# A change to a kernel

A Trainium2 kernel in raw Bass. Each change is traced through the code before it is run; then its result is given, and at the end why.

## The inputs

From the reference program:

~~~python
kernel_name = 'mk_hybrid_d1_jaxref_r4_552f83'
~~~

The reference program's inputs, by name, type and shape:

~~~text
L0_attn_a_x: float32 [16, 1024, 256]
L0_attn_a_Wq: float32 [256, 1024]
L0_attn_a_Wk: float32 [256, 256]
L0_attn_a_Wv: float32 [256, 256]
L0_attn_a_Wconv: float32 [1536, 4]
L0_attn_a_Wa: float32 [256, 16]
L0_attn_a_Walpha: float32 [256, 16]
L0_attn_a_Wb: float32 [256, 4]
L0_attn_a_A_log: float32 [16]
L0_attn_a_dt_bias: float32 [16]
L0_attn_a_norm_w: float32 [64]
L0_attn_a_Wo: float32 [1024, 256]
L0_attn_b_W_in: float32 [1024, 256]
L0_attn_b_conv_w: float32 [512, 1, 4]
L0_attn_b_conv_b: float32 [512]
L0_attn_b_W_B: float32 [64, 512]
L0_attn_b_W_C: float32 [512, 64]
L0_attn_b_D_param: float32 [512]
L0_attn_b_W_out: float32 [256, 512]
L0_attn_b_ln_gamma: float32 [256]
L0_attn_b_ln_beta: float32 [256]
L0_ffn_W_r: float32 [256, 256]
L0_ffn_W_k: float32 [256, 256]
L0_ffn_W_v: float32 [256, 256]
L0_ffn_mu_r: float32 [256]
L0_ffn_mu_k: float32 [256]
~~~

## The kernel

This version passes the check below. Parts that the changes do not touch are left out, as marked.

~~~python
from contextlib import ExitStack
import concourse.bass as bass
from concourse import mybir
F32 = mybir.dt.float32
BF16 = mybir.dt.bfloat16
ALU = mybir.AluOpType
ACT = mybir.ActivationFunctionType
AX_X = mybir.AxisListType.X
P = 128
BATCH, T, D = 16, 1024, 256
HQ, HKV, DH = 16, 4, 64
BT = 256
CT = 64
NJ = BT // P
NC = BT // CT
NBLK = BATCH * T // BT
BPS = T // BT
DK = D // P
NPAIR = HKV // 2
REP = HQ // HKV
NT = NPAIR * REP
# ... lines 22 to 29 left out
class Stage:
    def __init__(self, sem, per, step=1):
        self.sem, self.per, self.step = sem, per, step
    def at(self, n, k):
# ... lines 34 to 47 stand in the diff
    ctx = ExitStack()
    with ctx:
        def sb(name, shape, dt=F32):
            return ctx.enter_context(nc.sbuf_tensor(name, shape, dt))
        def stage(name, per, step=1):
            return Stage(ctx.enter_context(nc.semaphore(name)), per, step)
# ... lines 54 to 70 left out
        gam = sb("gam", [P, D])
        bet3 = sb("bet3", [P, D])
        norm_w = sb("norm_w", [P, 1])
# ... lines 74 to 80 stand in the diff
        head_mean = sb("head_mean", [P, NT, HQ])
        decay = sb("decay", [STATE, 1])
        no_halo = sb("no_halo", [P, QKV, KW - 1])
# ... lines 84 to 86 left out
        xres = sb("xres", [P, 2, NJ, D])
        xn1 = sb("xn1", [P, NJ, D])
        xn = sb("xn", [P, NJ, D])
# ... lines 90 to 115 left out
        g3 = sb("g3", [96, BT], BF16)
        sc3 = sb("sc3", [96, BT], BF16)
        gcol = sb("gcol", [P, NT, NC])
        wlast = sb("wlast", [P, NT, NC])
        expG = sb("expG", [P, NT, BT])
        M = sb("M", [P, NT, BT])
        sq = expG
        Pb = sb("Pb", [P, 3, NT, CT])
        x1 = sb("x1", [P, NT, CT])
        x2 = sb("x2", [P, NT, CT])
# ... lines 126 to 136 left out
        r_t = sb("r_t", [P, NJ * D])
        kr = sb("kr", [P, DK, BT])
# ... lines 139 to 147 left out
        z3 = f_out
# ... lines 149 to 151 left out
        w_ready = stage("w_ready", 0)
# ... lines 153 to 155 left out
        LNS = {1: 0, 2: 1, 3: 2, 4: 3, 5: 4}
# ... lines 157 to 167 left out
        k_root = stage("k_norm_root", 1)
        k_log = stage("k_norm_log", 1)
# ... lines 170 to 177 stand in the diff
        x1_scaled = stage("x1_scaled", NC)
        x2_scaled = stage("x2_scaled", NC)
# ... lines 180 to 187 left out
        f_sq = {i: stage(f"ffn{i}_squared", 1) for i in (2, 4)}
        f_res = {i: stage(f"ffn{i}_residual", 1) for i in (2, 4)}
# ... lines 190 to 195 left out
        def fill(use, n):
            b, i = USE[use]
            return drained_[b].at(n, i)
        def filled(use, n):
            b, i = USE[use]
            return full[b].at(n, i + 1)
        def drained(use, n):
            b, i = USE[use]
            return drained_[b].at(n, i + 1)
        def full_sem(use):
            return full[USE[use][0]].sem
        def free_sem(use):
            return drained_[USE[use][0]].sem
        def psum(use):
            return bank[USE[use][0]]
# ... lines 211 to 213 left out
        loads = [
            (w_qkv[:], "w_qkv"), (w_gate[:], "w_gate"), (w_beta[:], "w_beta"), (w_o[:], "w_o"), (w_conv[:], "w_conv"),
# ... lines 216 to 225 stand in the diff
            with engine.Fori(1, BATCH) as b:
                for q in range(BPS):
# ... lines 228 to 234 left out
        def _(sp):
            for tile, name in loads:
                sp.dma_start(tile, a[name]).then_inc(w_loaded.sem, 16)
            def load(n, slot):
                sp.wait_ge(*drained("wo", n - 2))
# ... lines 240 to 257 left out
        def _(pe):
# ... lines 259 to 271 left out
                mm.then_inc(full_sem("gate"), 1)
# ... lines 273 to 278 left out
                mm.then_inc(full_sem("bz"), 1)
            def qkv(u, n):
# ... lines 281 to 288 left out
            def kv_transposes(name, src, p, done, n):
                use = (name, p)
                pe.wait_ge(*silu.at(n, done))
                pe.wait_ge(*fill(use, n))
                for c in range(NC):
                    mm = pe.transpose(psum(use)[:, c * P:(c + 1) * P], src[:, p, c, :], ident[:])
                mm.then_inc(full_sem(use), 1)
            def decay_columns(n):
                pe.wait_ge(*g_steps.at(n, 8))
                pe.wait_ge(*fill("gcol", n))
                for c in range(NC):
                    for h, hs in halves:
                        mm = pe.matmul(psum("gcol")[hs, c * NT:(c + 1) * NT], g3[:, c * CT:(c + 1) * CT],
                                       head_cols[:, h * NT:(h + 1) * NT], start=True, stop=True)
                mm.then_inc(full_sem("gcol"), 1)
            def spread(name, src, g, n):
                use = (name, g)
                pe.wait_ge(*fill(use, n))
                for e in range(2):
# ... lines 308 to 313 stand in the diff
                for p in range(NPAIR):
                    mm = pe.matmul(psum(use)[:, p * REP * CT:(p + 1) * REP * CT], kT[:, p, t, :],
                                   src[:, p * REP:(p + 1) * REP, :], start=True, stop=True)
                mm.then_inc(full_sem(use), 1)
            def apply(name, values, Pi, scaled, m, t, n):
                use = (name, t)
                pe.wait_ge(*fill(use, n))
                for p in range(NPAIR):
                    pe.matmul(psum(use)[:, p * REP * CT:(p + 1) * REP * CT], values[:, p, t, :],
# ... lines 323 to 326 left out
                mm.then_inc(full_sem(use), 1)
# ... lines 328 to 332 left out
            def s1(t, n):
                if t == 0:
                    pe.wait_ge(*silu.at(n, NU))
                score("S1", qT[:, :, t * CT:(t + 1) * CT], t, n)
            def a1(t, n):
                pe.wait_ge(*k_normed.at(n, 2))
                pe.wait_ge(*drained(("S1", t), n))
                pe.wait_ge(*q_scaled.at(n, t + 1))
                pe.wait_ge(*h_placed.at(n, t))
                apply("A1", kD, 0, qE, 0, t, n)
            def s2(t, n):
                pe.wait_ge(*drained(("A1", t), n))
                score("S2", x1[:], t, n)
            def a2(t, n):
                pe.wait_ge(*drained(("S2", t), n))
                pe.wait_ge(*x1_scaled.at(n, t + 1))
                apply("A2", kD, 1, x1E, 0, t, n)
            def s3(t, n):
                pe.wait_ge(*drained(("A2", t), n))
                score("S3", x2[:], t, n)
            def o(t, n):
                pe.wait_ge(*drained(("S3", t), n))
                pe.wait_ge(*x2_scaled.at(n, t + 1))
                apply("O", vD, 2, x2E, 1, t, n)
            def new_state(t, n):
                pe.wait_ge(*r_scaled.at(n, t + 1))
                state(0, t, n)
                state(1, t, n)
# ... lines 361 to 367 left out
                    mm.then_inc(full_sem("ms"), 1)
# ... lines 369 to 376 left out
                mm.then_inc(full_sem("wo"), 1)
            def ffn_receptance(L, m):
# ... lines 379 to 386 left out
            def ffn_keys(L, m):
# ... lines 388 to 395 left out
            def ffn_values(L, m):
# ... lines 397 to 404 left out
            def ssm_in(u, m):
# ... lines 406 to 414 left out
            def ssm_b(m):
                pe.wait_ge(*silu3.at(m, 2))
                pe.wait_ge(*fill("bu", m))
                for e in range(NE):
                    mm = pe.matmul(psum("bu")[0:STATE, 0:BT], w_b[:, e, :], uT[:, e, :], start=e == 0, stop=e == NE - 1)
                mm.then_inc(full_sem("bu"), 1)
            def ssm_c(v, m):
                use = ("y", v)
                pe.wait_ge(*scan3.at(m, 1))
                pe.wait_ge(*fill(use, m))
# ... lines 425 to 427 left out
                mm.then_inc(full_sem(use), 1)
            def ssm_out(m):
                pe.wait_ge(*gated3.at(m, 2))
                pe.wait_ge(*fill("out", m))
# ... lines 432 to 434 left out
                                       start=e == 0, stop=e == NE - 1)
                mm.then_inc(full_sem("out"), 1)
# ... lines 437 to 546 stand in the diff
        @block.scalar
        def _(act):
            act.wait_ge(w_loaded.sem, 16 * len(loads))
            act.activation(neg_a[:], neg_a[:], ACT.Exp).then_inc(s_exp_a.sem, 1)
            def copy_out(use, n, dst, func=ACT.Copy, scale=1.0):
                act.wait_ge(*filled(use, n))
                act.activation(dst, psum(use)[:, 0:512], func, scale=scale).then_inc(free_sem(use), 1)
            def gate_exps(n, q):
                act.wait_ge(*drained("gate", n))
# ... lines 556 to 559 left out
                act.wait_ge(*drained("bz", n))
# ... lines 561 to 597 left out
                ins.then_inc(kv_done.sem, 1)
            def exp_spread(g, n):
# ... lines 600 to 608 stand in the diff
                act.wait_ge(*drained(("Hs1", t), n))
                if t >= 1:
                    act.wait_ge(*filled(("O", t - 1), n))
# ... lines 612 to 615 left out
            def o_out(t, n):
                use = ("O", t)
                act.wait_ge(*filled(use, n))
                src, ts = psum(use)[:].rearrange("p (i t) -> p i t", i=NT), slice(t * CT, (t + 1) * CT)
                act.activation(sq[:, :, ts], src, ACT.Square).then_inc(o_sq.sem, 1)
                act.activation(oT[:, :, ts], src, ACT.Copy).then_inc(free_sem(use), 1)
            def o_sqrt(n):
                act.wait_ge(*drained("ms", n))
                act.activation(part[0:HQ, :], part[0:HQ, :], ACT.Sqrt).then_inc(o_root.sem, 1)
            def xf_out(L, m):
                use = ("xt", L)
                act.wait_ge(*filled(use, m))
                act.activation(xfT[:, :, 1:], psum(use)[:].rearrange("p (k t) -> p k t", k=DK), ACT.Copy)\
                   .then_inc(free_sem(use), 1)
            def ffn_in(L, m, q):
                xf_out(L, m)
                kept, s = last_col[:, (2, 4).index(L), :], f_shift[L]
                act.activation(xfT[:, :, 0], kept, ACT.Copy).then_inc(s.sem, 1)
# ... lines 634 to 639 stand in the diff
                act.wait_ge(*halo3.at(m, 1))
                act.activation(raw3[:, 2 * u:2 * u + 2, KW - 1:], psum(use)[:].rearrange("p (e t) -> p e t", e=2), ACT.Copy)
# ... lines 642 to 645 left out
                ins.then_inc(free_sem(use), 1)
            def ssm_gate(u, m):
                copy_out(("in", 2 + u), m, sg[:, 2 * u:2 * u + 2, :].rearrange("p e t -> p (e t)"), ACT.Silu)
            def ssm_silu(u, m):
                act.wait_ge(*conv3.at(m, 6 * u + 6))
                act.activation(uT[:, 2 * u:2 * u + 2, :], y3[:, u], ACT.Silu).then_inc(silu3.sem, 1)
            def ssm_bu(m):
                act.wait_ge(*filled("bu", m))
                act.activation(bu[:], psum("bu")[0:STATE, 0:BT], ACT.Copy, scale=INPUT_FACTOR).then_inc(free_sem("bu"), 1)
            def step(n, q):
# ... lines 656 to 691 stand in the diff
                    silu_out(3, n)
                    raw_out(5, n)
# ... lines 694 to 696 left out
                    act.wait_ge(*drained(("vt", 0), n))
                    act.wait_ge(*drained(("vt", 1), n))
                    stack(1, vD, n)
                    silu_out(5, n)
# ... lines 701 to 743 stand in the diff
            dve.wait_ge(s_exp_a.sem, 1)
            dve.tensor_scalar(neg_a[:], neg_a[:], -1.0, None, ALU.mult).then_inc(w_ready.sem, 1)
            def norm_stats(i, n, src):
                s, L = ln_dve[i], LNS[i]
                for j in range(NJ):
                    dve.bn_stats(ln_stats[:, L, j, :], src[:, j, :]).then_inc(s.sem, 1)
                dve.drain()
                for j in range(NJ):
                    dve.bn_aggr(ln_mv[:, L, j, :], ln_stats[:, L, j, :]).then_inc(s.sem, 1)
                dve.wait_ge(*s.at(n, 2 * NJ))
                dve.tensor_scalar(ln_ve[:, L, :], ln_mv[:, L, :, 1], EPS_LN, None, ALU.add).then_inc(s.sem, 1)
            def norm_apply(i, n, src, dst):
                s, L = ln_dve[i], LNS[i]
                dve.wait_ge(*ln_root[i].at(n, 1))
                for j in range(NJ):
                    dve.tensor_scalar(dst[:, j, :], src[:, j, :], ln_mv[:, L, j, 0:1], ln_rs[:, L, j:j + 1],
                                      ALU.subtract, ALU.mult).then_inc(s.sem, 1)
            def gate_args(n, q):
                dve.wait_ge(*filled("gate", n))
                dve.tensor_scalar(az[:], psum("gate")[0:HQ, 0:BT], dt_bias[:, 0:1], None, ALU.add)
                dve.tensor_scalar(al[:, q % 2], psum("gate")[32:32 + HQ, 0:BT], -1.0, 40.0, ALU.mult, ALU.min)\
                   .then_inc(free_sem("gate"), 1)
                dve.wait_ge(*filled("bz", n))
                dve.tensor_copy(beta_z[:].rearrange("q (p c) -> q p c", p=NPAIR),
                                psum("bz")[:, 0:NC * NPAIR].rearrange("q (c p) -> q p c", c=NC)).then_inc(free_sem("bz"), 1)
# ... lines 769 to 783 left out
            def convolve(u, n):
                dve.wait_ge(*drained(("qkv", u), n))
                taps(conv, 6 * u, n, y[:, u % 2], raw, w_conv, 2 * u)
# ... lines 787 to 797 left out
            def log_decay(n):
# ... lines 799 to 806 left out
            def k_norms(n):
# ... lines 808 to 812 left out
                dve.tensor_scalar(k_nrm[:], k_nr[:], EPS, None, ALU.add).then_inc(k_red.sem, 1)
                dve.wait_ge(*k_red.at(n, 3))
                dve.reciprocal(k_rn[:], k_nrm[:]).then_inc(k_red.sem, 1)
            def v_out(p, n):
                use = ("vt", p)
                dve.wait_ge(*filled(use, n))
                dve.wait_ge(*beta_done.at(n, 2))
                dve.tensor_tensor(vD[:, p], psum(use)[:].rearrange("s (c d) -> s c d", c=NC),
                                  beta[:, p * NC:(p + 1) * NC].unsqueeze(2).broadcast_to([P, NC, P]), ALU.mult)\
                   .then_inc(free_sem(use), 1)
            def decay_cols(n):
                dve.wait_ge(*filled("gcol", n))
                dve.wait_ge(*k_log.at(n, 1))
                src = psum("gcol")[:, 0:NC * NT].rearrange("q (c p i) -> q p i c", c=NC, p=NPAIR)
                lns = k_ln[:].rearrange("q (p c) -> q p c", p=NPAIR).unsqueeze(2).broadcast_to([P, NPAIR, REP, NC])
# ... lines 828 to 835 stand in the diff
                                  psum(use)[:].rearrange("s (f t) -> s f t", t=CT), cols, ALU.subtract)\
                   .then_inc(free_sem(use), 1)
            def weigh(name, i, t, n):
                use = (name, t)
                dve.wait_ge(*filled(use, n))
                dve.tensor_tensor(Pb[:, i], psum(use)[:].rearrange("s (i t) -> s i t", i=NT),
                                  M[:, :, t * CT:(t + 1) * CT], ALU.mult).then_inc(free_sem(use), 1)
            def correct(name, dst, t, n):
                use = (name, t)
                dve.wait_ge(*filled(use, n))
                dve.scalar_tensor_tensor(dst[:], psum(use)[:].rearrange("s (i t) -> s i t", i=NT), -DAMP,
                                         qT[:, :, t * CT:(t + 1) * CT], ALU.mult, ALU.add).then_inc(free_sem(use), 1)
            def add_state(p, t, n, q):
                use = (f"Hs{p}", t)
                dve.wait_ge(*filled(use, n))
# ... lines 851 to 859 left out
                dve.tensor_tensor(part[0:HQ, :], psum("ms")[0:HQ, 0:BT], al[:, q % 2], ALU.add).then_inc(free_sem("ms"), 1)
# ... lines 861 to 873 left out
                dve.tensor_tensor(xres[:, q % 2], psum("wo")[:].rearrange("s (j d) -> s j d", j=NJ), xin[:, q % 2], ALU.add)\
                   .then_inc(free_sem("wo"), 1)
            def ffn_mix(L, m):
                dve.wait_ge(*f_shift[L].at(m, 3))
                for i in range(2):
                    for k in range(DK):
                        dve.scalar_tensor_tensor(mixed[:, i, k, :], diff[:, k, :], mu[:, i, k:k + 1], xfT[:, k, 0:BT],
                                                 ALU.mult, ALU.add).then_inc(f_mix[L].sem, 1)
            def ffn_out(L, m, q):
# ... lines 883 to 888 left out
            def ssm_taps(u, m):
                dve.wait_ge(*drained(("in", u), m))
                taps(conv3, 6 * u, m, y3[:, u], raw3, conv3_w, 2 * u)
            def ssm_scan(m, q):
# ... lines 893 to 901 left out
            def ssm_skip(v, m):
# ... lines 903 to 909 left out
            def ssm_norm_stats(m):
                dve.wait_ge(*filled("out", m))
                dve.tensor_tensor(z3, psum("out")[:].rearrange("p (j d) -> p j d", j=NJ), xn[:], ALU.add)\
                   .then_inc(free_sem("out"), 1)
                dve.wait_ge(*drained("out", m))
                norm_stats(5, m, z3)
            def step(n, q):
                attention, later, last = parts(n)
                m, qm = n - 1, (q - 1) % BPS
                l, ql = n - 2, (q - 2) % BPS
                if attention:
                    dve.wait_ge(*x_loaded[q % 2].at(n, 16 - 8 * (q % 2)))
                    norm_stats(1, n, xin[:, q % 2])
                    norm_apply(1, n, xin[:, q % 2], xn1)
# ... lines 924 to 944 stand in the diff
                if later:
# ... lines 946 to 962 stand in the diff
                if later:
# ... lines 964 to 1038 stand in the diff
        def _(pool):
            for tile in (kT, vT, Hd, Hst, part, g3, sc3, raw, raw3, last_col, h_last, no_halo):
                pool.memset(tile[:], 0.0)
            pool.memset(decay[:], DECAY)
            pool.memset(half_neg[:], -0.5)
            pool.memset(half_pos[:], 0.5).then_inc(w_ready.sem, 1)
            pool.wait_ge(w_loaded.sem, 16 * len(loads))
            pool.wait_ge(*w_ready.at(0, N_READY))
            def rstd(i, n):
                L = LNS[i]
                pool.wait_ge(*ln_dve[i].at(n, 2 * NJ + 1))
                pool.tensor_tensor(ln_rs[:, L, :], ln_ve[:, L, :], half_neg[:, 0:NJ], ALU.pow).then_inc(ln_root[i].sem, 1)
            def k_squares(n):
                pool.wait_ge(*drained(("S3", NC - 1), n - 1))
                for p in range(NPAIR):
                    pool.wait_ge(*drained(("kt", p), n))
                    pool.tensor_tensor(M[:, 2 * p:2 * p + 2, :].rearrange("s a t -> s (a t)"),
                                       kD[:, p].rearrange("s c d -> s (c d)"), kD[:, p].rearrange("s c d -> s (c d)"),
                                       ALU.mult).then_inc(k_sq.sem, 1)
                pool.wait_ge(*k_red.at(n, 2))
                pool.tensor_tensor(k_nr[:], k_ss[:], half_pos[:], ALU.pow).then_inc(k_root.sem, 1)
            def k_normalize(n):
                pool.wait_ge(*k_red.at(n, 4))
# ... lines 1062 to 1072 stand in the diff
                nrm = k_nrm[:].rearrange("s (p c) -> s p c", p=NPAIR).unsqueeze(2).broadcast_to([P, NPAIR, REP, NC])
                pool.tensor_tensor(wlast[:].rearrange("s (p i) c -> s p i c", p=NPAIR), last, nrm, ALU.mult)\
                    .then_inc(w_last.sem, 1)
            def scale_rows(dst, src, t):
                return pool.tensor_tensor(dst[:], src, expG[:, :, t * CT:(t + 1) * CT], ALU.mult)
            def scale_q(t, n):
                if t >= 1:
                    pool.wait_ge(*filled(("A1", t - 1), n))
                scale_rows(qE, qT[:, :, t * CT:(t + 1) * CT], t).then_inc(q_scaled.sem, 1)
            def weigh_kv(t, n):
                if t >= 1:
                    pool.wait_ge(*filled(("Hs1", t - 1), n))
                src = kv[:, :, t].rearrange("s p m d -> s p (m d)").unsqueeze(2).broadcast_to([P, NPAIR, REP, 2 * DH])
                wts = wlast[:, :, t].rearrange("s (p i) -> s p i", p=NPAIR).unsqueeze(3).broadcast_to([P, NPAIR, REP, 2 * DH])
                pool.tensor_tensor(R[:], src, wts, ALU.mult).then_inc(r_scaled.sem, 1)
            def decay_state(t, n):
# ... lines 1089 to 1092 left out
                dec = expG[:, :, (t + 1) * CT - 1:(t + 1) * CT].broadcast_to([P, NT, 2 * DH])
                pool.tensor_tensor(Hst[:], Hst[:], dec, ALU.mult).then_inc(h_decayed.sem, 1)
            def ffn_diff(L, m):
                s = f_shift[L]
# ... lines 1097 to 1105 stand in the diff
                                   ALU.mult).then_inc(gated3.sem, 1)
            def ssm_affine(m, q):
                pool.wait_ge(*ln_dve[5].at(m, 3 * NJ + 1))
                g_ = gam[:].unsqueeze(1).broadcast_to([P, NJ, D])
                b_ = bet3[:].unsqueeze(1).broadcast_to([P, NJ, D])
                pool.tensor_tensor(z3, z3, g_, ALU.mult).then_inc(l3_res.sem, 1)
                pool.wait_ge(*l3_res.at(m, 1))
                pool.tensor_tensor(z3, z3, b_, ALU.add).then_inc(l3_res.sem, 1)
                pool.wait_ge(*l3_res.at(m, 2))
                pool.tensor_tensor(xres[:, q % 2], xres[:, q % 2], z3, ALU.add).then_inc(l3_res.sem, 1)
            def x1_rows(t, n):
                pool.wait_ge(*drained(("A1", t), n))
                if t >= 1:
                    pool.wait_ge(*filled(("A2", t - 1), n))
                scale_rows(x1E, x1[:], t).then_inc(x1_scaled.sem, 1)
            def x2_rows(t, n):
                pool.wait_ge(*drained(("A2", t), n))
                if t >= 1:
                    pool.wait_ge(*filled(("O", t - 1), n))
                scale_rows(x2E, x2[:], t).then_inc(x2_scaled.sem, 1)
            def step(n, q):
                attention, later, last = parts(n)
                m, qm = n - 1, (q - 1) % BPS
                l, ql = n - 2, (q - 2) % BPS
                if attention:
                    rstd(1, n)
                if later:
# ... lines 1133 to 1158 stand in the diff
                    pool.wait_ge(*w_last.at(n, 1))
# ... lines 1160 to 1182 stand in the diff
    return np.ascontiguousarray(np.asarray(w).reshape(n, P, -1).transpose(1, 0, 2))
def _laid_out(i):
# ... lines 1185 to 1194 left out
    gate = np.zeros((D, 48), np.float32)
# ... lines 1196 to 1244 left out
~~~

## The check

Each version is built for the chip and then run in the instruction-level simulator with its race detector on. The run must end, and the outputs must be finite and agree with the reference within bounds. A version can fail by a data race, a semaphore race, a deadlock, NaN or inf, wrong values, a read of memory that it has not written, or a refusal by the build. The simulator fills memory that was never written with NaN and refuses most reads of bytes that still belong to an earlier tile.

## Change 1, to the kernel above

~~~diff
--- before.py
+++ after.py
@@ -34,14 +34,14 @@
         value = (n * self.per + k) * self.step
         return self.sem, max(value, 0) if isinstance(value, int) else value
 BANK_USES = [
-    ["xt1", "bz", ("qkv", 1), ("qkv", 3), ("kt", 1), ("vt", 0), ("qkv", 5), ("gbc", 0), ("gbc", 2)],
-    ["gate", ("qkv", 0), ("qkv", 2), ("kt", 0), ("qkv", 4), ("vt", 1), "gcol", ("gbc", 1), ("gbc", 3)],
+    ["xt1", "bz", ("qkv", 1), ("qkv", 3), ("kt", 1), ("vt", 0), ("qkv", 5), ("gbc", 0), ("mask", 0)],
+    ["gate", ("qkv", 0), ("qkv", 2), ("kt", 0), ("qkv", 4), ("vt", 1), "gcol", ("gbc", 1), ("mask", 1)],
     [("r", 2), ("v", 2), ("in", 0), ("in", 2), "bu", ("y", 1), ("xt", 4), ("k", 4)],
     [("xt", 2), ("k", 2), ("xt", 3), ("in", 1), ("in", 3), ("y", 0), "out", ("r", 4), ("v", 4)],
-    [x for t in range(NC) for x in (("S1", t), ("Hs0", t))] + ["ms"],
-    [x for t in range(NC) for x in (("Hs1", t), ("A2", t))] + [("bc", 0), ("bc", 2)],
-    [x for t in range(NC) for x in (("A1", t), ("S2", t))] + [("bc", 1), ("bc", 3)],
-    [x for t in range(NC) for x in (("S3", t), ("O", t))] + ["wo"],
+    [("gbc", 2), ("mask", 2)] + [x for t in range(NC) for x in (("S1", t), ("Hs0", t))] + ["ms", ("bc", 0)],
+    [x for t in range(NC) for x in (("Hs1", t), ("A2", t))] + [("bc", 1), "wo"],
+    [("gbc", 3), ("mask", 3)] + [x for t in range(NC) for x in (("A1", t), ("S2", t))] + [("bc", 2)],
+    [x for t in range(NC) for x in (("S3", t), ("O", t))] + [("bc", 3)],
 ]
 USE = {use: (b, i) for b, uses in enumerate(BANK_USES) for i, use in enumerate(uses)}
 def hybrid_block_kernel(nc: bass.Bass, a: dict, out: bass.AP):
@@ -74,7 +74,8 @@
         dt_bias = sb("dt_bias", [HQ, 1])
         neg_a = sb("neg_a", [HQ, 1])
         ident = sb("ident", [P, P])
-        causal = sb("causal", [P, CT])
+        ident_b = sb("ident_b", [P, P], BF16)
+        causal = sb("causal", [P, CT], BF16)
         chunk_start = sb("chunk_start", [HQ, BT])
         head_rows = sb("head_rows", [96, NT, P], BF16)
         head_cols = sb("head_cols", [96, HQ], BF16)
@@ -170,8 +171,6 @@
         k_normed = stage("k_normed", 2)
         kv_done = stage("kv_stacked", 2)
         gcol_done = stage("gcol_done", 1)
-        exp_g = stage("exp_g_done", 4)
-        masked = stage("decay_masked", 4)
         exp_m = stage("exp_m_done", 4)
         w_last = stage("w_last_done", 1)
         q_scaled = stage("q_scaled", NC)
@@ -216,10 +215,10 @@
             (f_r[:], "f_r"), (f_k[:], "f_k"), (f_v[:], "f_v"), (mu[:], "mu"), (w_in[:], "w_in"), (w_b[:], "w_b"), (w_c[:], "w_c"),
             (w_out[:], "w_out"), (conv3_w[:], "conv3_w"), (conv3_b[:], "conv3_b"), (d_skip[:], "d_skip"), (gam[:], "gam"),
             (bet3[:], "bet3"), (norm_w[:], "norm_w"), (dt_bias[:], "dt_bias"), (neg_a[:], "a_log"), (ident[:], "ident"),
-            (causal[:], "causal"), (chunk_start[:], "chunk_start"), (M[0:96, :, 0:P], "head_rows"), (M[0:96, 0, P:P + HQ], "head_cols"),
+            (M[:, 1, P:P + CT], "causal"), (chunk_start[:], "chunk_start"), (M[0:96, :, 0:P], "head_rows"), (M[0:96, 0, P:P + HQ], "head_cols"),
             (head_mean[:], "head_mean"),
         ]
-        N_READY = 6
+        N_READY = 8
         def blocks(engine, step):
             for q in range(BPS):
                 step(q, q)
@@ -308,6 +307,11 @@
                     mm = pe.matmul(psum(use)[:, e * BT:(e + 1) * BT], head_rows[:, 2 * g + e, :], src[:],
                                    start=True, stop=True)
                 mm.then_inc(full_sem(use), 1)
+            def add_mask(g, n):
+                use = ("mask", g)
+                pe.wait_ge(*fill(use, n))
+                pe.matmul(psum(use)[:], ident_b[:], causal[:].unsqueeze(1).broadcast_to([P, 512 // CT, CT]),
+                          start=False, stop=True, skip_group_check=True).then_inc(full_sem(use), 1)
             def score(name, src, t, n):
                 use = (name, t)
                 pe.wait_ge(*fill(use, n))
@@ -437,110 +441,117 @@
             def step(n, q):
                 attention, later, last = parts(n)
                 m, l = n - 1, n - 2
+                if later:
+                    a2(NC - 2, m)
+                if last:
+                    ssm_b(l)
                 if attention:
                     transposes("xt1", n, xn1, 1)
                 if later:
-                    a2(NC - 2, m)
+                    a1(NC - 1, m)
+                    s3(NC - 2, m)
+                if last:
+                    ssm_c(0, l)
+                    ssm_c(1, l)
+                if later:
+                    new_state(NC - 1, m)
                 if attention:
                     gates(n)
                 if later:
-                    a1(NC - 1, m)
+                    o(NC - 2, m)
+                    s2(NC - 1, m)
+                if attention:
+                    qkv(0, n)
+                    qkv(1, n)
+                if later:
+                    a2(NC - 1, m)
                 if last:
                     ssm_out(l)
                 if later:
-                    s3(NC - 2, m)
-                    new_state(NC - 1, m)
-                if attention:
-                    qkv(0, n)
-                if later:
-                    s2(NC - 1, m)
-                    o(NC - 2, m)
-                if attention:
-                    qkv(1, n)
-                if later:
-                    a2(NC - 1, m)
                     head_means(0, m)
                     s3(NC - 1, m)
+                if attention:
+                    qkv(2, n)
+                if later:
+                    o(NC - 1, m)
                 if last:
                     transposes(("xt", 4), l, xn, 4)
                 if attention:
-                    qkv(2, n)
-                if later:
-                    o(NC - 1, m)
-                if last:
-                    ffn_receptance(4, l)
-                if attention:
                     qkv(3, n)
-                if last:
-                    ffn_keys(4, l)
-                if attention:
                     kv_transposes("kt", kT, 0, 1, n)
                     kv_transposes("kt", kT, 1, 1, n)
                 if later:
                     head_means(1, m)
+                if last:
+                    ffn_receptance(4, l)
                 if attention:
                     qkv(4, n)
                 if last:
-                    ffn_values(4, l)
+                    ffn_keys(4, l)
                 if attention:
                     kv_transposes("vt", vT, 0, 2, n)
                     kv_transposes("vt", vT, 1, 2, n)
                     qkv(5, n)
+                if last:
+                    ffn_values(4, l)
                 if later:
                     pe.wait_ge(*o_var.at(m, 6))
                     for g in range(4):
                         spread("bc", sc3, g, m)
                 if attention:
                     decay_columns(n)
-                    spread("gbc", g3, 0, n)
+                    for g in range(4):
+                        spread("gbc", g3, g, n)
+                    for g in range(4):
+                        add_mask(g, n)
+                    s1(0, n)
                 if later:
                     attention_out(m)
-                if attention:
-                    for g in range(1, 4):
-                        spread("gbc", g3, g, n)
-                if later:
-                    transposes(("xt", 2), m, xn, 2)
-                    ffn_receptance(2, m)
-                    ffn_keys(2, m)
                     if not attention:
+                        transposes(("xt", 2), m, xn, 2)
+                        ffn_receptance(2, m)
+                        ffn_keys(2, m)
                         ffn_values(2, m)
                         transposes(("xt", 3), m, xn, 3)
                         for u in range(4):
                             ssm_in(u, m)
-                        ssm_b(m)
-                        ssm_c(0, m)
-                        ssm_c(1, m)
                 if not attention:
                     return
-                for t in range(NC - 1):
-                    s1(t, n)
-                    if later and t == 0:
-                        ffn_values(2, m)
-                    if later and t == 1:
-                        ssm_in(2, m)
-                    if t >= 1:
-                        a2(t - 1, n)
-                    if later and t == 2:
-                        ssm_b(m)
-                    a1(t, n)
-                    if later and t == 0:
-                        transposes(("xt", 3), m, xn, 3)
-                    if later and t == 1:
-                        ssm_in(3, m)
-                    if t >= 1:
-                        s3(t - 1, n)
-                    if later and t == 2:
-                        ssm_c(0, m)
-                        ssm_c(1, m)
-                    new_state(t, n)
-                    if t >= 1:
-                        o(t - 1, n)
-                    if later and t == 0:
-                        ssm_in(0, m)
-                    s2(t, n)
-                    if later and t == 0:
-                        ssm_in(1, m)
-                s1(NC - 1, n)
+                a1(0, n)
+                new_state(0, n)
+                s2(0, n)
+                if later:
+                    transposes(("xt", 2), m, xn, 2)
+                s1(1, n)
+                a2(0, n)
+                a1(1, n)
+                s3(0, n)
+                if later:
+                    ffn_receptance(2, m)
+                new_state(1, n)
+                if later:
+                    ffn_keys(2, m)
+                o(0, n)
+                s2(1, n)
+                s1(2, n)
+                if later:
+                    ffn_values(2, m)
+                a2(1, n)
+                a1(2, n)
+                if later:
+                    transposes(("xt", 3), m, xn, 3)
+                s3(1, n)
+                new_state(2, n)
+                if later:
+                    ssm_in(0, m)
+                    ssm_in(1, m)
+                o(1, n)
+                s2(2, n)
+                if later:
+                    ssm_in(2, m)
+                s1(3, n)
+                if later:
+                    ssm_in(3, m)
             pe.wait_ge(*w_ready.at(0, N_READY))
             pe.wait_ge(*(w_loaded.sem, 16 * len(loads)))
             blocks(pe, step)
@@ -600,9 +611,9 @@
                 use = ("gbc", g)
                 act.wait_ge(*filled(use, n))
                 act.activation(expG[:, 2 * g:2 * g + 2, :], psum(use)[:].rearrange("p (e t) -> p e t", e=2), ACT.Exp)\
-                   .then_inc(exp_g.sem, 1)
+                   .then_inc(free_sem(use), 1)
             def exp_mask(g, n):
-                act.wait_ge(*masked.at(n, g + 1))
+                act.wait_ge(*drained(("mask", g), n))
                 act.activation(M[:, 2 * g:2 * g + 2, :], M[:, 2 * g:2 * g + 2, :], ACT.Exp).then_inc(exp_m.sem, 1)
             def place_state(t, n):
                 act.wait_ge(*drained(("Hs0", t), n))
@@ -634,6 +645,11 @@
                 act.wait_ge(*s.at(m, 1))
                 act.wait_ge(*drained(("xt", L), m))
                 act.activation(kept, no_halo[:, 0:DK, 0] if q == BPS - 1 else xfT[:, :, BT], ACT.Copy).then_inc(s.sem, 1)
+            def ffn_act(L, m):
+                copy_out(("r", L), m, r_t[:], ACT.Tanh, 0.5)
+                copy_out(("k", L), m, kr[:].rearrange("p e t -> p (e t)"), ACT.Relu)
+                act.wait_ge(*drained(("k", L), m))
+                act.activation(kr[:], kr[:], ACT.Square).then_inc(f_sq[L].sem, 1)
             def ssm_raw(u, m):
                 use = ("in", u)
                 act.wait_ge(*filled(use, m))
@@ -656,36 +672,36 @@
                 attention, later, last = parts(n)
                 m, qm = n - 1, (q - 1) % BPS
                 l, ql = n - 2, (q - 2) % BPS
+                if last:
+                    ssm_bu(l)
                 if attention:
                     copy_out("xt1", n, xT1[:].rearrange("p k t -> p (k t)"))
                     keep_halo(halo, raw, q, n, conv.at(n, 0))
                     gate_exps(n, q)
+                if later:
+                    o_out(NC - 2, m)
+                if attention:
                     raw_out(0, n)
                 if later:
-                    o_out(NC - 2, m)
                     place_state(NC - 1, m)
                 if attention:
                     raw_out(1, n)
-                if last:
-                    ffn_in(4, l, ql)
-                if attention:
                     silu_out(0, n)
                     raw_out(2, n)
                 if later:
                     o_out(NC - 1, m)
                 if attention:
                     silu_out(1, n)
-                if last:
-                    copy_out(("r", 4), l, r_t[:], ACT.Tanh, 0.5)
-                if attention:
                     raw_out(3, n)
                 if last:
-                    copy_out(("k", 4), l, kr[:].rearrange("p e t -> p (e t)"), ACT.Relu)
+                    ffn_in(4, l, ql)
                 if attention:
                     copy_out(("kt", 0), n, kD[:, 0].rearrange("p c s -> p (c s)"))
                     copy_out(("kt", 1), n, kD[:, 1].rearrange("p c s -> p (c s)"))
                     silu_out(2, n)
                     raw_out(4, n)
+                if last:
+                    ffn_act(4, l)
                 if later:
                     o_sqrt(m)
                 if attention:
@@ -701,43 +717,36 @@
                     log_norms(n)
                     for g in range(4):
                         exp_spread(g, n)
-                if later:
-                    ffn_in(2, m, qm)
-                if attention:
                     for g in range(4):
                         exp_mask(g, n)
-                if later:
-                    copy_out(("r", 2), m, r_t[:], ACT.Tanh, 0.5)
-                    copy_out(("k", 2), m, kr[:].rearrange("p e t -> p (e t)"), ACT.Relu)
+                    place_state(0, n)
+                if later:
+                    ffn_in(2, m, qm)
+                    ffn_act(2, m)
+                if attention:
+                    o_out(0, n)
+                    place_state(1, n)
+                if later:
                     xf_out(3, m)
                     keep_halo(halo3, raw3, qm, m, conv3.at(m, 0))
                     ssm_raw(0, m)
                     ssm_raw(1, m)
-                    if not attention:
-                        ssm_gate(0, m)
-                        ssm_gate(1, m)
-                        ssm_silu(0, m)
-                        ssm_silu(1, m)
-                        ssm_bu(m)
-                if not attention:
-                    return
-                for t in range(NC - 1):
-                    place_state(t, n)
-                    if t >= 1:
-                        o_out(t - 1, n)
-                    if later and t == 0:
-                        ssm_gate(0, m)
-                        ssm_gate(1, m)
-                        ssm_silu(0, m)
-                    if later and t == 1:
-                        ssm_silu(1, m)
-                        ssm_bu(m)
+                if attention:
+                    o_out(1, n)
+                    place_state(2, n)
+                if later:
+                    ssm_gate(0, m)
+                    ssm_gate(1, m)
+                    ssm_silu(0, m)
+                    ssm_silu(1, m)
             act.wait_ge(*w_ready.at(0, N_READY))
             blocks(act, step)
         @block.vector
         def _(dve):
             dve.wait_ge(w_loaded.sem, 16 * len(loads))
             dve.tensor_scalar(w_o[:], w_o[:], norm_w[:, 0:1], None, ALU.mult).then_inc(w_ready.sem, 1)
+            dve.tensor_copy(ident_b[:], ident[:]).then_inc(w_ready.sem, 1)
+            dve.tensor_copy(causal[:], M[:, 1, P:P + CT]).then_inc(w_ready.sem, 1)
             dve.tensor_copy(head_rows[:], M[0:96, :, 0:P]).then_inc(w_ready.sem, 1)
             dve.tensor_copy(head_cols[:], M[0:96, 0, P:P + HQ]).then_inc(w_ready.sem, 1)
             dve.tensor_scalar(f_v[:], f_v[:], 0.5, None, ALU.mult).then_inc(w_ready.sem, 1)
@@ -828,8 +837,8 @@
                 dve.tensor_tensor(gcol[:].rearrange("q (p i) c -> q p i c", p=NPAIR), src, lns, ALU.add)\
                    .then_inc(free_sem("gcol"), 1)
             def decay_diff(g, n):
-                use = ("gbc", g)
-                dve.wait_ge(*exp_g.at(n, g + 1))
+                use = ("mask", g)
+                dve.wait_ge(*filled(use, n))
                 dve.wait_ge(*drained("gcol", n))
                 cols = gcol[:, 2 * g:2 * g + 2, :].rearrange("s e c -> s (e c)").unsqueeze(2).broadcast_to([P, 2 * NC, CT])
                 dve.tensor_tensor(M[:, 2 * g:2 * g + 2, :].rearrange("s e (c t) -> s (e c) t", c=NC),
@@ -924,21 +933,21 @@
                 if later:
                     dve.wait_ge(*x2_scaled.at(m, NC - 2))
                     correct("A2", x2, NC - 2, m)
-                if attention:
-                    gate_args(n, q)
-                if later:
                     dve.wait_ge(*x1_scaled.at(m, NC - 1))
                     correct("A1", x1, NC - 1, m)
+                if last:
+                    ssm_scan(l, ql)
+                if later:
                     weigh("S3", 2, NC - 2, m)
-                if last:
-                    ssm_norm_stats(l)
-                if later:
                     add_state(0, NC - 1, m, qm)
                     add_state(1, NC - 1, m, qm)
-                if last:
-                    norm_apply(5, l, z3, z3)
+                if attention:
+                    gate_args(n, q)
                 if later:
                     weigh("S2", 1, NC - 1, m)
+                if last:
+                    ssm_skip(0, l)
+                    ssm_skip(1, l)
                 if attention:
                     gate_sums(n, q)
                     convolve(0, n)
@@ -946,17 +955,18 @@
                     dve.wait_ge(*x2_scaled.at(m, NC - 1))
                     correct("A2", x2, NC - 1, m)
                 if last:
+                    ssm_norm_stats(l)
+                if later:
+                    weigh("S3", 2, NC - 1, m)
+                if last:
+                    norm_apply(5, l, z3, z3)
+                if attention:
+                    convolve(1, n)
+                    log_decay(n)
+                if last:
                     dve.wait_ge(*l3_res.at(l, 3))
                     norm_stats(4, l, xres[:, ql % 2])
-                if later:
-                    weigh("S3", 2, NC - 1, m)
-                if last:
                     norm_apply(4, l, xres[:, ql % 2], xn)
-                if attention:
-                    convolve(1, n)
-                    log_decay(n)
-                if last:
-                    ffn_mix(4, l)
                 if attention:
                     convolve(2, n)
                     k_norms(n)
@@ -964,75 +974,77 @@
                     head_vars(m, qm)
                 if attention:
                     convolve(3, n)
+                if last:
+                    ffn_mix(4, l)
+                if attention:
                     v_out(0, n)
                     v_out(1, n)
                 if later:
                     head_scales(m)
                 if attention:
                     convolve(4, n)
-                if last:
-                    ffn_out(4, l, ql)
                 if later:
                     for g in range(4):
                         scale_o(g, m)
+                if last:
+                    ffn_out(4, l, ql)
                 if attention:
                     convolve(5, n)
                     decay_cols(n)
+                    for g in range(4):
+                        decay_diff(g, n)
                 if later:
                     attention_residual(m, qm)
                     dve.wait_ge(*drained("wo", m))
                     norm_stats(2, m, xres[:, qm % 2])
                 if attention:
-                    decay_diff(0, n)
-                    decay_diff(1, n)
+                    dve.wait_ge(*exp_m.at(n, 4))
+                    weigh("S1", 0, 0, n)
                 if later:
                     norm_apply(2, m, xres[:, qm % 2], xn)
-                if attention:
-                    decay_diff(2, n)
-                    decay_diff(3, n)
-                if later:
-                    ffn_mix(2, m)
                     if not attention:
+                        ffn_mix(2, m)
                         ffn_out(2, m, qm)
                         dve.wait_ge(*f_res[2].at(m, 1))
                         norm_stats(3, m, xres[:, qm % 2])
                         norm_apply(3, m, xres[:, qm % 2], xn)
                         ssm_taps(0, m)
                         ssm_taps(1, m)
-                        ssm_scan(m, qm)
-                        ssm_skip(0, m)
-                        ssm_skip(1, m)
                 if not attention:
                     return
-                dve.wait_ge(*exp_m.at(n, 4))
-                for t in range(NC - 1):
-                    weigh("S1", 0, t, n)
-                    if later and t == 0:
-                        ffn_out(2, m, qm)
-                        dve.wait_ge(*f_res[2].at(m, 1))
-                        norm_stats(3, m, xres[:, qm % 2])
-                        norm_apply(3, m, xres[:, qm % 2], xn)
-                    if t >= 1:
-                        if t >= 2:
-                            dve.wait_ge(*x2_scaled.at(n, t - 1))
-                        correct("A2", x2, t - 1, n)
-                    if later and t == 2:
-                        ssm_scan(m, qm)
-                    if t >= 1:
-                        dve.wait_ge(*x1_scaled.at(n, t))
-                    correct("A1", x1, t, n)
-                    if t >= 1:
-                        weigh("S3", 2, t - 1, n)
-                    if later and t == 2:
-                        ssm_skip(0, m)
-                        ssm_skip(1, m)
-                    add_state(0, t, n, q)
-                    add_state(1, t, n, q)
-                    weigh("S2", 1, t, n)
-                    if later and t == 0:
-                        ssm_taps(0, m)
-                        ssm_taps(1, m)
-                weigh("S1", 0, NC - 1, n)
+                correct("A1", x1, 0, n)
+                add_state(0, 0, n, q)
+                add_state(1, 0, n, q)
+                weigh("S2", 1, 0, n)
+                weigh("S1", 0, 1, n)
+                if later:
+                    ffn_mix(2, m)
+                correct("A2", x2, 0, n)
+                dve.wait_ge(*x1_scaled.at(n, 1))
+                correct("A1", x1, 1, n)
+                weigh("S3", 2, 0, n)
+                add_state(0, 1, n, q)
+                add_state(1, 1, n, q)
+                weigh("S2", 1, 1, n)
+                weigh("S1", 0, 2, n)
+                if later:
+                    ffn_out(2, m, qm)
+                    dve.wait_ge(*f_res[2].at(m, 1))
+                    norm_stats(3, m, xres[:, qm % 2])
+                dve.wait_ge(*x2_scaled.at(n, 1))
+                correct("A2", x2, 1, n)
+                if later:
+                    norm_apply(3, m, xres[:, qm % 2], xn)
+                dve.wait_ge(*x1_scaled.at(n, 2))
+                correct("A1", x1, 2, n)
+                weigh("S3", 2, 1, n)
+                add_state(0, 2, n, q)
+                add_state(1, 2, n, q)
+                weigh("S2", 1, 2, n)
+                weigh("S1", 0, 3, n)
+                if later:
+                    ssm_taps(0, m)
+                    ssm_taps(1, m)
             dve.wait_ge(*w_ready.at(0, N_READY))
             blocks(dve, step)
         @block.gpsimd
@@ -1062,11 +1074,6 @@
                 for p in range(NPAIR):
                     rn = k_rn[:, p * NC:(p + 1) * NC].unsqueeze(2).broadcast_to([P, NC, P])
                     pool.tensor_tensor(kD[:, p], kD[:, p], rn, ALU.mult).then_inc(k_normed.sem, 1)
-            def mask(g, n):
-                pool.wait_ge(*drained(("gbc", g), n))
-                view = M[:, 2 * g:2 * g + 2, :].rearrange("s e (c t) -> s (e c) t", c=NC)
-                pool.tensor_tensor(view, view, causal[:].unsqueeze(1).broadcast_to([P, 2 * NC, CT]), ALU.add)\
-                    .then_inc(masked.sem, 1)
             def last_weights(n):
                 pool.wait_ge(*exp_m.at(n, 4))
                 last = M[:].rearrange("s (p i) (c t) -> s p i c t", p=NPAIR, c=NC)[:, :, :, :, CT - 1]
@@ -1097,9 +1104,6 @@
                 pool.wait_ge(*s.at(m, 1))
                 pool.wait_ge(*drained(("xt", L), m))
                 pool.tensor_tensor(diff[:], xfT[:, :, 1:], xfT[:, :, 0:BT], ALU.subtract).then_inc(s.sem, 1)
-            def ffn_square(L, m):
-                pool.wait_ge(*drained(("k", L), m))
-                pool.tensor_tensor(kr[:], kr[:], kr[:], ALU.mult).then_inc(f_sq[L].sem, 1)
             def ssm_gated(v, m):
                 pool.wait_ge(*drained(("y", v), m))
                 pool.tensor_tensor(yT[:, 2 * v:2 * v + 2, :], yT[:, 2 * v:2 * v + 2, :], sg[:, 2 * v:2 * v + 2, :],
@@ -1133,26 +1137,18 @@
                     x2_rows(NC - 2, m)
                     x1_rows(NC - 1, m)
                 if last:
+                    ssm_gated(0, l)
+                    ssm_gated(1, l)
+                if later:
+                    x2_rows(NC - 1, m)
+                if last:
                     rstd(5, l)
                     ssm_affine(l, ql)
-                if later:
-                    x2_rows(NC - 1, m)
-                if last:
                     rstd(4, l)
                     ffn_diff(4, l)
                 if attention:
                     k_squares(n)
                     k_normalize(n)
-                if last:
-                    ffn_square(4, l)
-                if later:
-                    rstd(2, m)
-                if attention:
-                    for g in range(4):
-                        mask(g, n)
-                if later:
-                    ffn_diff(2, m)
-                if attention:
                     last_weights(n)
                     scale_q(0, n)
                     pool.wait_ge(*kv_done.at(n, 2))
@@ -1160,23 +1156,30 @@
                     weigh_kv(0, n)
                     decay_state(0, n)
                 if later:
-                    ffn_square(2, m)
-                    rstd(3, m)
+                    rstd(2, m)
+                if attention:
+                    x1_rows(0, n)
+                    scale_q(1, n)
+                if later:
+                    ffn_diff(2, m)
                     if not attention:
-                        ssm_gated(0, m)
-                        ssm_gated(1, m)
+                        rstd(3, m)
                 if not attention:
                     return
-                for t in range(NC - 1):
-                    if t >= 1:
-                        x2_rows(t - 1, n)
-                    x1_rows(t, n)
-                    if later and t == 2:
-                        ssm_gated(0, m)
-                        ssm_gated(1, m)
-                    scale_q(t + 1, n)
-                    weigh_kv(t + 1, n)
-                    decay_state(t + 1, n)
+                weigh_kv(1, n)
+                decay_state(1, n)
+                x2_rows(0, n)
+                x1_rows(1, n)
+                scale_q(2, n)
+                weigh_kv(2, n)
+                decay_state(2, n)
+                if later:
+                    rstd(3, m)
+                x2_rows(1, n)
+                x1_rows(2, n)
+                scale_q(3, n)
+                weigh_kv(3, n)
+                decay_state(3, n)
             blocks(pool, step)
 def _tiles(w, n):
     import numpy as np
~~~

### Trace

**Step 1. The hunks in order.**
- `BANK_USES`: four ("mask", g) uses appear, gbc 2 and 3 move to banks 4 and 6, and the bc uses and wo move.
- Buffers: `ident_b` is added and `causal` becomes BF16.
- Stages: `exp_g` and `masked` are removed.
- Loads: causal is staged in `M[:, 1, P:P+CT]`. `N_READY` goes from 6 to 8.
- PE: `add_mask` is added and the step is reordered.
- ACT: `exp_spread` now frees the gbc use, `exp_mask` waits on drained mask, `ffn_act` is added, the step is reordered.
- DVE: two setup copies are added, `decay_diff` reads the mask use, the step is reordered.
- Pool: `mask` and `ffn_square` are removed and the step is reordered.

**Step 2. Setup.** Are the staged loads disjoint? causal takes columns 128..191 of row 1. head_rows takes columns 0..127 of all rows, and head_cols takes columns 128..143 of row 0. Nothing overlaps. DVE waits for `16 * len(loads)` before copying. The two added increments match 6 + 2 = 8, and Pool's first write of M in `k_squares` comes after `pool.wait_ge(*w_ready.at(0, N_READY))`. `ident_b` and `causal` are therefore written before PE or Pool starts its steps.

**Step 3. Order of uses in the banks.** Does PE issue each bank's uses in list order?
- Bank 0: xt1, bz, qkv 1, qkv 3, kt 1, vt 0, qkv 5, gbc 0, mask 0. PE issues them so.
- Bank 4: gbc 2, mask 2, S1 0, Hs0 0, ..., S1 3 at the end of step n. In the next step come Hs0 3 from `new_state(NC - 1, m)`, ms, bc 0, and only then gbc 2 of the new block.
- Bank 5: A2 3, bc 1, wo, then Hs1 0. `attention_out(m)` precedes `new_state(0, n)`.
- Bank 6: gbc 3, mask 3, A1 0, S2 0, ..., S2 3, bc 2.
- Bank 7: S3 3, O 3, bc 3.
- Bank 2: r2, v2, in0, in2, then bu, y1, xt4, k4 in the following step. Bank 3: xt2, k2, xt3, in1, in3, y0, out, r4, v4. Both agree with PE's order.

The list positions agree with the calls in a middle trip.

**Step 4. Handshake for the mask.** `add_mask(0, n)` waits `fill(("mask", 0), n)`, which is drained_[0] at 9n + 8. `exp_spread` supplies that increment through `free_sem(use)` for gbc 0, position 7. The ACT read of the unmasked row is thus complete before PE adds into the same bank. The mask's own increment makes `filled` 9n + 9, which `decay_diff` awaits. After its read DVE frees position 8, and `exp_mask` waits for exactly that. The removed `exp_g` and `masked` waits have replacements, and no bank conflict follows here.

**Step 5. Is the added matmul legal?** The stationary operand is `ident_b`, 128 by 128 BF16. The moving operand is causal broadcast to [128, 8, 64], which is 512 columns. The output is 512 fp32 columns, one 2 KiB bank. Both operands are BF16 and in SBUF. Shape and memory are sound; `start=False` is what needs tracing.

**Step 6. What does `start=False` add onto?** The uses gbc g and mask g share a bank, and the mask must meet set written-bits in all 512 columns. `spread` is:
- `for e in range(2):`
- `mm = pe.matmul(psum(use)[:, e * BT:(e + 1) * BT], head_rows[:, 2 * g + e, :], src[:],` with `start=True, stop=True`.

With BT = 256, e = 0 writes columns 0..255 and e = 1 writes columns 256..511. The Trainium skill, on its PSUM page, states that a matmul with `first_mm` clears the written-bits over the whole 2 KiB bank in each quadrant it touches, not just over its own columns, and leaves the data.

By hand for g = 0:
- e = 0 clears all 512 columns' bits, then writes 0..255 and sets those bits.
- e = 1 writes all 128 partitions, so it clears all four quadrants' bits for 512 columns, then sets only 256..511.
- Afterwards columns 0..255 hold good data with bits clear.

`exp_spread` reads the data and is unaffected, since clearing touches no data. ACT reads also leave the bits alone.

Then `add_mask` runs with `start=False`. Columns 256..511 have set bits, so causal is added. Columns 0..255 have clear bits, so causal overwrites the spread rows. `skip_group_check=True` only silences a check and sets no bit.

**Step 7. Does anything restore the lost rows?** `decay_diff` computes `psum(use) - cols` into `M[:, 2 * g:2 * g + 2, :]`. For index 2g it yields causal - gcol instead of G_t + causal - gcol; index 2g + 1 is right. `exp_mask` takes Exp of both. The same happens for g = 1, 2, 3 and in every block, so four of the eight NT rows carry wrong decay. `weigh` multiplies M into S1, S2 and S3, and `last_weights` takes its last columns for the state update. The fault reaches O and the output on every schedule.

**Step 8. Size of the error.** The factor exp(G_t) is missing. For a decaying G the weights become too large, and they pass through three weighings. Overflow to inf is possible if G falls far inside a 64-step chunk. The input ranges and the g computation are in left-out lines, so overflow cannot be established. A finite mismatch is established, and the head normalization hides only a common scale per position.

**Step 9. Remaining places.** `ffn_act` waits `drained(("k", L), m)` before squaring in place, so ACT's own read-after-write is ordered. `x1_rows(0, n)` on Pool waits for drained A1 0, which DVE supplies in `correct("A1", x1, 0, n)` after `weigh("S1", 0, 0, n)`; PE's `a1(0, n)` needs `scale_q(0, n)`, issued earlier on Pool. No cycle appears. `sq = expG` is overwritten by `exp_spread(0, n)` only after gbc 0, which PE issues after both `head_means` calls; matmuls complete in program order.

**Step 10. Weighing.** The handshakes, bank order and setup hold in the printed lines. The cleared written-bits are certain on every schedule and raise no error, so the forecast is wrong values from the first block. Inf from overgrown weights is the nearest alternative.

Verdict before the run: it gives wrong values (chance of passing: 14 in 100).

### Result

The version produced NaN or inf.

~~~text
NonfiniteError: dt.float32@M_set:[[2048, 128], [1, 512]]_acted has 7220 nonfinite elements, 11.016845703125%
~~~

## Trying a fix

Step 6 found it. The 512 columns over 128 partitions in the message are one two-row write to `M`; 7220 nonfinite elements are its 11.0168%. Exp overflows where `add_mask` lost the spread rows. A mask matmul must follow its own half's `start=True` before the other half's.

~~~diff
--- before.py
+++ after.py
@@ -311,6 +311,10 @@
                 use = ("mask", g)
                 pe.wait_ge(*fill(use, n))
-                pe.matmul(psum(use)[:], ident_b[:], causal[:].unsqueeze(1).broadcast_to([P, 512 // CT, CT]),
-                          start=False, stop=True, skip_group_check=True).then_inc(full_sem(use), 1)
+                for e in range(2):
+                    half = psum(use)[:, e * BT:(e + 1) * BT]
+                    pe.matmul(half, head_rows[:, 2 * g + e, :], g3[:], start=True, stop=False)
+                    mm = pe.matmul(half, ident_b[:], causal[:].unsqueeze(1).broadcast_to([P, NC, CT]),
+                                   start=False, stop=True)
+                mm.then_inc(full_sem(use), 1)
             def score(name, src, t, n):
                 use = (name, t)
~~~

Each half is spread again and masked at once, while its 256 columns' bits are set; the second half's start clears only bits of finished data. The group is ordinary, so `skip_group_check` goes. The one increment per use stays, after the last matmul. The new risk is the later read of `g3`, whose writer is left out; a DVE or ACT writer in the next block follows the mask drain. A second, hidden fault in the reordering remains possible. Chance of passing: 85 in 100.

The patched version passed the check.

The run confirms that masking each half before the next start removes the failure; it was not made on a chip. The patch cures the fault. It gives up adding onto the rows already spread: `add_mask` repeats eight spread matmuls per block and issues eight mask matmuls, not four. The cause's "must" is too strong: clearing once in `spread`, with `start=e == 0`, would also leave all 512 bits set. The `g3` risk rests on left-out lines.

## Why change 1 failed

The Trainium skill's PSUM page gives the rule: a matmul with `first_mm` clears the written-bits of its whole 2 KiB bank in the quadrants it touches, and a later one without it overwrites, with no error, where a bit is clear. A chip would be harmed too. Before the change `spread` had the same `start=True`, but Pool's `mask` added causal in SBUF, so no matmul was added onto the spread rows.

The trace in hindsight. The cause was reached in steps 6 and 7; the class went wrong in steps 8 and 10. Step 8 closed with "overflow cannot be established" and "A finite mismatch is established". The second phrase was assumed: nothing bounded causal - gcol.

The printed code pointed the other way. `decay_diff` subtracts gcol so that it offsets the spread row before Exp; with the row gone, the exponent is -gcol plus a mask that is meant to vanish where the entry is allowed. It has no printed cap, and `exp_mask` applies Exp straight after. The check also fails on inf on the way, so `exp_mask` is met before any output is compared. The exact magnitude rests on inputs not printed, so NaN or inf could be made the likelier class, not proved. Step 8's remark that head normalization hides a common scale was also untested. The handshake and bank-order findings of steps 3 and 4 hold, and the patched version passed with them unchanged.

To carry over. When a later matmul with `start=False` is added onto a bank filled in column pieces, check that no other piece's `start=True` comes between a piece's write and the addition to it. If the lost term was cancelling inside an Exp, weigh overflow at that Exp before wrong values at the output.
